# A change to a kernel

A Trainium2 kernel in raw Bass. Each change is traced through the code before it is run; then its result is given, and at the end why.

## The inputs

From the reference program:

~~~python
kernel_name = 'mk_gps_d1_gnn_r16_cf8a9a'
~~~

The reference program's inputs, by name, type and shape:

~~~text
x: float32 [6250, 256]
src: int32 [100000]
dst: int32 [100000]
L0_gnn_W1: float32 [256, 256]
L0_gnn_b1: float32 [256]
L0_gnn_W2: float32 [256, 256]
L0_gnn_b2: float32 [256]
L0_mix_Wq: float32 [256, 256]
L0_mix_Wkv: float32 [512, 256]
L0_mix_Wproj: float32 [256, 256]
L0_mix_bproj: float32 [256]
L0_ffn_Wr: float32 [256, 8]
L0_ffn_br: float32 [8]
L0_ffn_ln_g: float32 [8, 256]
L0_ffn_ln_b: float32 [8, 256]
L0_ffn_W1: float32 [8, 256, 1024]
L0_ffn_b1: float32 [8, 1024]
L0_ffn_W2: float32 [8, 1024, 256]
L0_ffn_b2: float32 [8, 256]
~~~

## The kernel

This version passes the check below. Parts that the changes do not touch are left out, as marked.

~~~python
import concourse.bass as bass
from concourse import mybir
from contextlib import ExitStack
F32 = mybir.dt.float32
F32R = mybir.dt.float32r
I32 = mybir.dt.int32
U16 = mybir.dt.uint16
BF16 = mybir.dt.bfloat16
ALU = mybir.AluOpType
ACT = mybir.ActivationFunctionType
AX = mybir.AxisListType
DVE_ENGINE, PE_ENGINE, SP_ENGINE = mybir.EngineType.DVE, mybir.EngineType.PE, mybir.EngineType.SP
P = 128
N, D, E = 6250, 256, 100000
NT = -(-N // P)
# ... lines 16 to 23 left out
CODE = 1 << 13
# ... lines 25 to 28 left out
SG = -(-STEPS // P)
# ... lines 30 to 34 left out
HEADS, HD = 8, 32
NX, HID = 8, 1024
KC = D // P
HC = HID // P
TS = 256
FT = (2 * N + NX * (TS - 1)) // TS
SC = FT * TS // P
DUMP = FT * TS
FAR = 1 << 13
assert N <= FAR
WIDE = KC * HID + HC * D
O_W2 = KC * HID
SPLIT = 2 * -(-NX * WIDE // (2 * NT))
SMALL = HC + 2 * KC + D
O_B1 = 0
O_G = O_B1 + HC
O_B = O_G + KC
O_B2 = O_B + KC
SP_P, SP_W = 125, 800
assert SP_P * SP_W == E
XCH = 7
XIN = NT // XCH
# ... lines 57 to 66 left out
def gps_layer(nc, x, src, dst, wqkv, wproj, bproj, gw1, gb1, gw2, gb2, wr, br, wide, vectors, out):
    whole = ExitStack()
    sems = {}
    def sem(name):
        if name not in sems:
            sems[name] = nc.alloc_semaphore(name=name)
        return sems[name]
# ... lines 74 to 81 left out
    def sb(ctx, name, shape, dt=F32):
        return ctx.enter_context(nc.sbuf_tensor(name, shape, dt))
    def banks(ctx, n):
        return [ctx.enter_context(nc.psum_tensor(f"{ctx_name[0]}_bank{i}", [P, 512], F32)) for i in range(n)]
# ... lines 86 to 91 left out
    e_dst = dram("edges_dst", [ET * P, 1], I32)
    e_src = dram("edges_src", [ET * P, 1], I32)
    tab_d = dram("step_words", [3, SG * P, 2], U16)
    table = [dram(f"rows_layer{i}", [n * P, D], F32) for i, n in enumerate((NT, NT))]
    rows_x = dram("rows_x", [1 + NT * P, DX], F32)
    w_hi = dram("w_hi", [P, NT * SPLIT], F32)
    w_lo = dram("w_lo", [P, NT * SPLIT], F32)
# ... lines 99 to 107 left out
    with whole, nc.allow_non_contiguous_dma("a few columns of one word"):
        node = sb(whole, "node", [P, BLOCKS, D])
        ident = sb(whole, "ident", [P, P])
        ones = sb(whole, "ones", [P, P])
# ... lines 112 to 120 left out
        slot_row = sb(whole, "slot_row", [P, SC], I32)
        slot_sum = sb(whole, "slot_sum", [P, SC], I32)
        slot_pick = sb(whole, "slot_pick", [P, SC, 2])
        which_i = sb(whole, "which_i", [1, FT], I32)
        acc_ctx = ExitStack()
# ... lines 126 to 131 stand in the diff
        dloc = sb(steps_ctx, "dloc", [P, SG * P])
        srcs = sb(steps_ctx, "srcs", [P, ET], I32)
        words = sb(steps_ctx, "words", [3, SG * P, 2], U16)
# ... lines 135 to 144 left out
        pre_ctx = ExitStack()
        first = sb(pre_ctx, "first", [P, SG], I32)
# ... lines 147 to 153 left out
        padd = sb(pre_ctx, "padd", [1, EPAD], I32)
        pads = sb(pre_ctx, "pads", [1, EPAD], I32)
# ... lines 156 to 164 left out
        def load_x(eng, c):
            n = XCH - (c == XIN - 1)
            eng.dma_start(node[:, c * XCH:c * XCH + n, :],
                          x[c * XCH * P:(c * XCH + n) * P, :].rearrange("(t p) d -> p t d", p=P)).then_inc(sem(f"x_in{c}"), 16)
        with ExitStack() as ph:
            ctx_name[0] = "order"
            d_pm = sb(ph, "d_pm", [SP_P, SP_W + 1], I32)
            s_pm = sb(ph, "s_pm", [SP_P, SP_W], I32)
            b_i = sb(ph, "b_i", [SP_P, SP_W + 1], I32)
# ... lines 174 to 178 left out
            rank_i = sb(ph, "rank_i", [SP_P, SP_W], I32)
            tri = sb(ph, "tri", [P, P])
            bcur = sb(ph, "bcur", [SP_P, 1])
            base = sb(ph, "base", [SP_P, 1])
# ... lines 183 to 186 left out
            with nc.Block() as block:
                @block.sync
                def _(sp):
                    sp.dma_start(d_pm[:, 0:SP_W], dst.rearrange("(p w) -> p w", w=SP_W)).then_inc(sem("dpm"), 16)
                    sp.wait_ge(sem("edge_mem"), 4)
                    with nc.allow_non_contiguous_dma("one word per row of edges"):
                        sp.dma_start(d_pm[0:SP_P - 1, SP_W:SP_W + 1],
                                     dst.rearrange("(p w) -> p w", w=SP_W)[1:SP_P, 0:1]).then_inc(sem("dpm_next"), 16)
                        first_of_tiles(sp, dst, "first")
                    sp.dma_start(e_dst[0:E, :].rearrange("(a b) o -> a (b o)", a=32),
                                 dst.rearrange("(a b) -> a b", a=32)).then_inc(sem("copy_d"), 16)
                    sp.dma_start(e_dst[E:ET * P, :].rearrange("n o -> o n"), padd[:, :]).then_inc(sem("copy_d"), 16)
                    sp.dma_start(e_src[0:E, :].rearrange("(a b) o -> a (b o)", a=32),
                                 src.rearrange("(a b) -> a b", a=32)).then_inc(sem("copy_s"), 16)
                    sp.dma_start(e_src[E:ET * P, :].rearrange("n o -> o n"), pads[:, :]).then_inc(sem("copy_s"), 16)
                @block.scalar
                def _(a):
                    a.wait_ge(sem("dpm"), 16)
                    load_x(a, 0)
                @block.gpsimd
                def _(pool):
                    pool.memset(ones[:, :], 1.0).then_inc(sem("consts"), 1)
# ... lines 209 to 212 left out
                    pool.iota(iota_n[:, :], pattern=[[1, P]], base=0, channel_multiplier=0,
                              allow_small_or_imprecise_dtypes=True).then_inc(sem("consts"), 1)
                    pool.iota(tile_no[:, :], pattern=[[P, SG]], base=0, channel_multiplier=1,
                              allow_small_or_imprecise_dtypes=True).then_inc(sem("consts"), 1)
                    pool.wait_ge(sem("consts"), 7)
                    pool.affine_select(out=ident[:, :], in_=ident[:, :], compare_op=ALU.not_equal, fill=1.0, base=0,
                                       pattern=[[-1, P]], channel_multiplier=1).then_inc(sem("consts"), 1)
                    pool.affine_select(out=tri[:, :], in_=ones[:, :], compare_op=ALU.is_gt, fill=0.0, base=0,
                                       pattern=[[1, P]], channel_multiplier=-1).then_inc(sem("consts"), 1)
                    pool.affine_select(out=valid[:, :], in_=valid[:, :], compare_op=ALU.is_gt, fill=0.0, base=N,
                                       pattern=[[-P, NT]], channel_multiplier=-1).then_inc(sem("consts"), 1)
                    pool.affine_select(out=hmask[:, :, :], in_=hmask[:, :, :], compare_op=ALU.is_ge, fill=0.0, base=0,
                                       pattern=[[P, KC], [-HD, HEADS]], channel_multiplier=1).then_inc(sem("consts"), 1)
                    pool.affine_select(out=tile_no[:, :], in_=tile_no[:, :], compare_op=ALU.is_gt, fill=float(PAD_DST), base=ET,
                                       pattern=[[-P, SG]], channel_multiplier=-1).then_inc(sem("consts"), 1)
                    pool.wait_ge(sem("consts"), 12)
                    pool.affine_select(out=hmask[:, :, :], in_=hmask[:, :, :], compare_op=ALU.is_gt, fill=0.0, base=HD,
                                       pattern=[[-P, KC], [HD, HEADS]], channel_multiplier=-1).then_inc(sem("consts"), 1)
                    pool.tensor_copy(ident_b[:, :], ident[:, :]).then_inc(sem("consts"), 1)
                    pool.memset(ones_b[:, :], 1.0).then_inc(sem("consts"), 1)
                    pool.iota(iota_s[:, :], pattern=[[1, SG * P]], base=0, channel_multiplier=0,
                              allow_small_or_imprecise_dtypes=True).then_inc(sem("prep_c"), 1)
                    pool.iota(s_no[:, :], pattern=[[P, SG]], base=0, channel_multiplier=1,
                              allow_small_or_imprecise_dtypes=True).then_inc(sem("prep_c"), 1)
                    pool.iota(s_no2[:, :, :], pattern=[[P, 2], [GP, 4]], base=0, channel_multiplier=1,
                              allow_small_or_imprecise_dtypes=True).then_inc(sem("prep_c"), 1)
                    pool.iota(iota_k[:, :], pattern=[[1, NT]], base=0, channel_multiplier=0,
                              allow_small_or_imprecise_dtypes=True).then_inc(sem("prep_c"), 1)
                    pool.wait_ge(sem("flag"), 1)
                    unordered = pool.value_load(flag[0:1, 0:1], min_val=0, max_val=1)
                    with pool.If(unordered > 0):
# ... lines 244 to 247 left out
                        with pool.Fori(0, SP_W) as j:
                            pool.tensor_copy(b_i[:, 0:1], rank_i[:, bass.ds(j, 1)]).then_inc(sem("ord_col"), 1)
                            pool.tensor_copy(b_i[:, 1:2], d_pm[:, bass.ds(j, 1)]).then_inc(sem("ord_col"), 1)
                            pool.tensor_copy(b_i[:, 2:3], s_pm[:, bass.ds(j, 1)]).then_inc(sem("ord_col"), 1)
# ... lines 252 to 263 left out
                def _(v):
# ... lines 265 to 280 left out
                    with v.If(unordered > 0):
# ... lines 282 to 287 left out
                        with v.Fori(0, NT) as b:
# ... lines 289 to 295 left out
                            v.tensor_tensor(shift[:, :], ps[0][0:SP_P, 0:1], base[:, :], ALU.add).then_inc(sem("ord2"), 1)
# ... lines 297 to 300 left out
                            v.tensor_tensor(base[:, :], base[:, :], ps[1][0:SP_P, 0:1], ALU.add).then_inc(sem("ord2"), 1)
# ... lines 302 to 305 left out
                def _(t):
                    t.wait_ge(sem("consts"), 15)
                    t.wait_ge(sem("viol"), 1)
                    t.matmul(ps[0][0:1, 0:1], viol[:, :], ones[0:SP_P, 0:1], start=True, stop=True).then_inc(sem("viol_sum"), 1)
                    t.wait_ge(sem("flag"), 1)
                    unordered = t.value_load(flag[0:1, 0:1], min_val=0, max_val=1)
                    with t.If(unordered > 0):
                        with t.Fori(0, NT) as b:
                            t.wait_ge(sem("ord_tot"), b + 1)
                            t.matmul(ps[0][0:SP_P, 0:1], tri[0:SP_P, 0:SP_P], viol[:, :], start=True, stop=True)
                            t.matmul(ps[1][0:SP_P, 0:1], ones[0:SP_P, 0:SP_P], viol[:, :], start=True, stop=True).then_inc(sem("ord_sum"), 1)
# ... lines 317 to 319 left out
        with ExitStack() as ph:
# ... lines 321 to 323 left out
            before = sb(ph, "before", [P, SG, SG * P], BF16)
# ... lines 325 to 360 left out
            with nc.Block() as block:
                @block.sync
                def _(sp):
# ... lines 364 to 377 left out
                    sp.dma_start(node[0:TAIL, NT - 1, :], x[(NT - 1) * P:N, :]).then_inc(sem("x_last"), 16)
# ... lines 379 to 391 left out
                    for c in range(XIN):
                        sp.wait_ge(sem("scaled_v"), (c + 1) * len(SCALE_V))
                        sp.wait_ge(sem("scaled_a"), (c + 1) * len(SCALE_A))
                        sp.dma_start(table[0][c * XCH * P:(c + 1) * XCH * P, :].rearrange("(t p) d -> p t d", p=P),
                                     accv[:, c * XCH:(c + 1) * XCH, :]).then_inc(sem("tab0"), 16)
                    sp.wait_ge(sem("tab0"), XIN * 16)
                @block.gpsimd
                def _(pool):
                    pool.wait_ge(sem("copy_d"), 32)
                    for g in range(SG):
                        pool.wait_ge(sem("t_i"), g + 1)
                        at = bass.IndirectOffsetOnAxis(ap=t_i[:, g:g + 1], axis=0)
                        pool.indirect_dma_start(rows_i[:, 0, g, :], None, e_dst_rows, at).then_inc(sem("rows_d"), 16)
                    pool.wait_ge(sem("counted"), 2)
                    pool.memset(acc[:, NT * D:BLOCKS * D], 0.0).then_inc(sem("acc_tail"), 1)
                @block.vector
                def _(v):
# ... lines 409 to 412 left out
                    def tiles_before(g):
                        lo = max(g - 1, 0) * P
                        v.tensor_scalar(before[:, g, lo:SG * P], iota_s[:, lo:SG * P], tb[:, g:g + 1], None,
                                        ALU.is_ge).then_inc(sem("before"), 1)
# ... lines 417 to 503 left out
                def _(t):
                    for s in range(SG):
                        t.wait_ge(sem("before"), s + 1)
# ... lines 507 to 555 left out
                def _(a):
                    load_x(a, 1)
                    for j, (lo, hi) in enumerate(ROW_COLS):
                        a.wait_ge(sem("z_i"), j + 1)
                        a.activation(dloc[:, lo:hi], ps_dst[:, lo:hi], ACT.Copy).then_inc(sem("dloc"), 1)
                    a.wait_ge(sem("hi_i"), 1)
                    a.activation(hi_b[:, :], hi_i[:, :], ACT.Copy).then_inc(sem("hi_b"), 1)
                    a.wait_ge(sem("rows_s"), 32)
                    n = ET % P
                    a.activation(rows_f[:, 0:SG - 1, :], rows_i[:, 1, 0:SG - 1, :], ACT.Copy).then_inc(sem("rows_f"), 1)
                    a.activation(rows_f[0:n, SG - 1, :], rows_i[0:n, 1, SG - 1, :], ACT.Copy).then_inc(sem("rows_f"), 1)
                    for j, (lo, hi) in enumerate(((0, 4 * P), (4 * P, ET))):
                        a.wait_ge(sem("rows_t"), j + 3)
                        a.activation(srcs[:, lo:hi], ps_src[:, lo:hi], ACT.Copy).then_inc(sem("srcs"), 1)
                    a.wait_ge(sem("var"), 1)
                    a.activation(rstd0[:, :], rstd0[:, :], ACT.Sqrt).then_inc(sem("std"), 1)
                    count_out(a, 0, 64, P, lambda to, of: a.activation(to, of, ACT.Copy))
                    count_out(a, 1, 160, GP, lambda to, of: a.activation(to, of, ACT.Copy))
                    a.wait_ge(sem("cnt_tp"), 2)
                    a.wait_ge(sem("cnt_t"), 1)
                    a.activation(cnt_t[0:GP - P, 1, :, :].rearrange("p g d -> p (g d)"), ps_tp[1][0:GP - P, :], ACT.Copy
                                 ).then_inc(sem("cnt_t"), 1)
                    a.wait_ge(sem("deg"), 1)
                    a.activation(deg[:, :], ps_deg, ACT.Sqrt, bias=ones[:, 0:1]).then_inc(sem("std"), 1)
                    a.wait_ge(sem("by"), 2)
                    for c in range(XIN):
                        for k in SCALE_A:
                            i = c * XCH + k
                            a.activation(accv[:, i, :], node[:, i, :], ACT.Identity, scale=by_x[:, i:i + 1], bias=by_1[:, i:i + 1]
                                         ).then_inc(sem("scaled_a"), 1)
# ... lines 586 to 594 left out
        def steps_until_free(n):
            _, regs = nc.values_load_multi_w_load_instructions(
# ... lines 597 to 618 left out
        def blocks_of(s):
            _, regs = nc.values_load_multi_w_load_instructions(
# ... lines 621 to 623 left out
        def tiles_of(s):
            _, regs = nc.values_load_multi_w_load_instructions(
# ... lines 626 to 628 left out
        def step_add(v, layer, s, block):
            if s > 0:
                v.wait_ge(sem(f"added{layer}"), s)
            to = acc[:, bass.ds(block, D)]
            v.tensor_tensor(to, to, step_bank(layer, s), ALU.add).wait_op(sem(f"summed{layer}"), s + 1, "sem-ge"
# ... lines 634 to 715 left out
        with ExitStack() as ph:
# ... lines 717 to 729 left out
            with nc.Block() as block:
                @block.sync
                def _(sp):
                    tiles_here(sp, 0)
                    for c in range(0, NT, 2):
                        n = min(2, NT - c)
                        sp.wait_ge(sem("c_u0"), c + n)
                        sp.dma_start(table[1][c * P:(c + n) * P, :].rearrange("(h p) d -> p h d", p=P),
                                     accv[:, c:c + n, :]).then_inc(sem("tab1"), 16)
                    sp.wait_ge(sem("tab1"), PAIRS * 16)
                @block.gpsimd
                def _(pool):
                    gathers(pool, 0, rows)
                @block.scalar
                def _(a):
                    def one(i, is_first):
                        if not is_first:
                            a.wait_ge(sem("m_xt_ps"), i)
                        a.activation(xc[:, :], tile(node, i), ACT.Identity, scale=rstd0[:, bass.ds(i, 1)],
                                     bias=nmr0[:, bass.ds(i, 1)]).then_inc(sem("m_xc"), 1)
                        a.wait_ge(sem("m_xt_ps"), i + 1)
                        a.activation(xt[:, :, :].rearrange("p c n -> p (c n)"), ps_t[:, 0:KC * P], ACT.Copy
                                     ).then_inc(sem("m_xt"), 1)
                        a.wait_ge(sem("m_qkv"), i + 1)
                        if not is_first:
                            a.wait_ge(sem("m_k"), i)
                        a.activation(eq[:, :], ps_q[:, :], ACT.Exp).then_inc(sem("m_exp"), 1)
                        if not is_first:
                            a.wait_ge(sem("m_kv"), i)
                        a.activation(vv[:, :], ps_v[:, 0:D], ACT.Copy).then_inc(sem("m_v"), 1)
                    for i in range(NT):
                        one(i, i == 0)
                    a.wait_ge(sem("c_const0"), 3)
                    for k in range(NT + 3):
                        tail_copy(a, 0, k, to_t, aggt)
                        if k == 1:
                            a.wait_ge(sem("ctx_w"), 1)
                            a.activation(ctx_q[:, :, :].rearrange("p c o -> p (c o)"), ps_c[:, :], ACT.Copy
                                         ).then_inc(sem("ctx_s"), 1)
                        tail_exp(a, 0, k - 2, zz, ez)
                        if 0 <= k - 3 < NT:
                            c = k - 3
                            a.wait_ge(sem("c_h0"), c + 1)
                            a.activation(accv[:, c, :], accv[:, c, :], ACT.Identity, scale=dis[:, c:c + 1],
                                         bias=ndis[:, c:c + 1]).then_inc(sem("c_u0"), 1)
                @block.vector
                def _(v):
# ... lines 777 to 812 left out
                @block.tensor
                def _(t):
# ... lines 815 to 817 left out
                    def between(i, k):
# ... lines 819 to 826 left out
                        if k == 3:
# ... lines 828 to 831 left out
                            for lo, n, to in ((0, 2 * D, ps_q), (2 * D, D, ps_v)):
                                for c in range(KC):
                                    ins = t.matmul(to[:, 0:n], xt[:, c, :], w_qkv[:, c, lo:lo + n],
                                                   start=(c == 0), stop=(c == KC - 1))
                            ins.then_inc(sem("m_qkv"), 1)
                        if k == 13:
                            t.wait_ge(sem("m_k"), i + 1)
                            t.wait_ge(sem("m_v"), i + 1)
                            for c in range(KC):
                                t.matmul(ps_c[:, c * P:(c + 1) * P], vv[:, c * P:(c + 1) * P], qk[:, c * P:(c + 1) * P],
                                         start=False, stop=False, skip_group_check=True)
                                ins = t.matmul(ps_k[:, c:c + 1], qk[:, c * P:(c + 1) * P], valid[:, bass.ds(i, 1)],
# ... lines 844 to 856 left out
                        if k == 3:
                            t.wait_ge(sem("ctx_s"), 1)
                        tail_tensor(t, 0, k, to_t, to_z, aggt)
# ... lines 860 to 865 stand in the diff
            ctx_name[0] = "l1"
            rows = sb(ph, "rows1", [P, ROWS, D])
            rows_flat = rows[:, :, :].rearrange("p r d -> p (r d)")
            sel = sb(ph, "sel1", [P, SELS, P])
# ... lines 870 to 883 left out
            with nc.Block() as block:
                @block.sync
                def _(sp):
                    tiles_here(sp, 1)
                    for c in range(XIN):
                        n = XCH - (c == XIN - 1)
                        sp.wait_ge(sem("c_u1"), (c + 1) * XCH)
                        sp.dma_start(out[c * XCH * P:(c * XCH + n) * P, :].rearrange("(t p) d -> p t d", p=P),
                                     node[:, c * XCH:c * XCH + n, :]).then_inc(sem("f_sums"), 16)
                    sp.dma_start(out[(NT - 1) * P:N, :], node[0:TAIL, NT - 1, :]).then_inc(sem("f_sums"), 16)
# ... lines 894 to 899 stand in the diff
                        if not is_first:
                            a.wait_ge(sem("a_xadd"), i)
                        if i < NT - 1:
                            a.dma_start(xb[:, :], x[i * P:(i + 1) * P, :]).then_inc(sem("a_x"), 16)
                        else:
                            a.wait_ge(sem("a_xzero"), 1)
                            a.dma_start(xb[0:TAIL, :], x[i * P:N, :]).then_inc(sem("a_x"), 16)
                        if not is_first:
                            a.wait_ge(sem("w_lo"), i)
                        a.dma_start(wraw[:, :], wide[:, i * SPLIT:(i + 1) * SPLIT]).then_inc(sem("w_raw"), 16)
                    def one(i, is_first):
# ... lines 911 to 913 left out
                        if not is_first:
                            a.wait_ge(sem("w_lo"), i)
                            for to, of in ((w_hi, whi), (w_lo, wlo)):
                                a.dma_start(to[:, (i - 1) * SPLIT:i * SPLIT], of[:, :].bitcast(F32)).then_inc(sem("w_st"), 16)
# ... lines 918 to 924 left out
                        a.activation(whi[:, :], wraw[:, :], ACT.Copy).then_inc(sem("w_hi"), 1)
# ... lines 926 to 934 left out
                    a.wait_ge(sem("w_lo"), NT)
                    for to, of in ((w_hi, whi), (w_lo, wlo)):
                        a.dma_start(to[:, (NT - 1) * SPLIT:NT * SPLIT], of[:, :].bitcast(F32)).then_inc(sem("w_st"), 16)
# ... lines 938 to 949 left out
                def _(v):
# ... lines 951 to 953 left out
                    def between(i, k):
# ... lines 955 to 970 left out
                        if k == 11:
                            v.wait_ge(sem("w_hi"), i + 1)
                            v.tensor_tensor(wlo[:, :], wraw[:, :], whi[:, :].bitcast(F32), ALU.subtract
                                            ).then_inc(sem("w_lo"), 1)
# ... lines 975 to 997 left out
                def _(t):
# ... lines 999 to 1028 left out
                    def tail(k):
                        tail_tensor(t, 1, k, to_t, to_z, aggt)
                        if k == 6:
                            t.wait_ge(sem("a_mix"), NT)
                            for c in range(KC):
                                ins = t.matmul(ps_l[:, NT * NX:(NT + 1) * NX], ones[:, :], w_r[:, c, :],
# ... lines 1035 to 1049 left out
                                ins = t.transpose(ps_xt[:, j * P:(j + 1) * P], node[:, c, j * P:(j + 1) * P], ident[:, :])
                            ins.then_inc(sem("f_t"), 1)
                    tensor_steps(t, 1, between, tail)
                    for k in range(IN_TAIL, NT + 8):
# ... lines 1054 to 1066 stand in the diff
            lo_c = sb(ph, "lo_c", [P, XIN, 2, XCH], BF16)
            nmr = sb(ph, "nmr", [P, NT])
            slot_any = sb(ph, "slot_any", [P, SC])
            mean2, gap, sq = (sb(ph, f"{n}f", [P, NT]) for n in ("mean2", "gap", "sq"))
            mean_f, var_f = sb(ph, "mean_f", [P, NT]), sb(ph, "var_f", [P, NT])
            rstd = sb(ph, "rstdf", [P, NT])
# ... lines 1073 to 1084 stand in the diff
            top = sb(ph, "top", [P, 2, NT])
            small = sb(ph, "small", [P, NT])
            gap_w, one_w = sb(ph, "gap_w", [P, NT]), sb(ph, "one_w", [P, NT])
            tot = sb(ph, "tot", [P, NX, NT])
            incl = sb(ph, "incl", [P, NX, NT])
# ... lines 1090 to 1096 stand in the diff
            ps_z, ps_a, ps_b = bk[0:2], bk[2], bk[3]
            with nc.Block() as block:
                @block.sync
                def _(sp):
                    sp.dma_start(rows_x[0:1, :], acc[0:1, (BLOCKS - 2) * D:(BLOCKS - 2) * D + DX]).then_inc(sem("f_rows"), 16)
                    sp.wait_ge(sem("f_w"), 3)
                    for c in range(XIN):
                        sp.wait_ge(sem("f_xn2"), (c + 1) * XCH)
# ... lines 1105 to 1137 stand in the diff
                    a.activation(rstd[:, :], rstd[:, :], ACT.Sqrt).then_inc(sem("f_std"), 1)
                    a.wait_ge(sem("f_var"), 2)
                    a.activation(both[:, :], both[:, :], ACT.Sqrt).then_inc(sem("f_std"), 1)
                    a.wait_ge(sem("f_nmr"), 1)
                    a.wait_ge(sem("c_u1"), NT)
                    a.wait_ge(sem("f_rows"), 16)
                    for i in range(NT):
                        if i == WEIGHTS_AT:
                            a.wait_ge(sem("f_gap"), 1)
                            a.activation(gap_w[:, :], gap_w[:, :], ACT.Exp).then_inc(sem("f_exp"), 1)
                        a.activation(xnv[:, i, 0:D], node[:, i, :], ACT.Identity, scale=both[:, i:i + 1], bias=nmr[:, i:i + 1]
                                     ).then_inc(sem("f_xn2"), 1)
                @block.tensor
                def _(t):
                    t.wait_ge(sem("f_m"), 1)
                    t.wait_ge(sem("f_c"), 8)
                    m = ec[:, :, :].rearrange("p t e -> p (t e)")
                    t.matmul(ps_a[:, 0:NT * NX], tri_b[:, :], m, start=True, stop=True)
                    t.matmul(ps_b[:, 0:NT * NX], ones_w[:, :], m, start=True, stop=True).then_inc(sem("f_cnt"), 1)
                    for c in range(XIN):
                        t.wait_ge(sem("f_hot"), c * 3 + 3)
                        for k in range(XCH):
                            for j in range(2):
                                ins = t.matmul(ps_z[j][:, 0:SC], lo_hot[c % 2][:, :, j * XCH + k], hi_id[c % 2][:, :, j * XCH + k],
                                               start=(c == 0 and k == 0), stop=(c == XIN - 1 and k == XCH - 1),
                                               skip_group_check=True)
                        ins.then_inc(sem("f_inv"), 1)
                @block.vector
                def _(v):
# ... lines 1167 to 1198 left out
                    v.wait_ge(sem("f_c"), 10)
# ... lines 1200 to 1223 left out
                    link(v, "f_v", v.tensor_tensor_scan(incl[:, :, :].rearrange(flat), keep[:, :, :].rearrange(flat),
                                                        tot[:, :, :].rearrange(flat), 0.0, ALU.mult, ALU.add))
                    link(v, "f_v", v.tensor_scalar(n_f[:, :], incl[:, :, NT - 1], float(TS - 1), None, ALU.add))
                    link(v, "f_v", v.tensor_copy(n_i[:, :], n_f[:, :]))
                    link(v, "f_v", v.tensor_scalar(n_i[:, :], n_i[:, :], -TS, None, ALU.bitwise_and))
                    link(v, "f_v", v.tensor_copy(n_f[:, :], n_i[:, :]))
                    link(v, "f_v", v.tensor_tensor_scan(st[:, :], one8[:, :], n_f[:, :], 0.0, ALU.mult, ALU.add))
                    link(v, "f_v", v.tensor_tensor(st[:, :], st[:, :], n_f[:, :], ALU.subtract))
                    link(v, "f_v", v.tensor_tensor(ge[:, :, :], st[0:1, None, :].to_broadcast([1, FT, NX]),
                                                   starts[:, :, None].to_broadcast([1, FT, NX]), ALU.is_le))
                    link(v, "f_v", v.tensor_reduce(which[:, :], ge[:, :, :], AX.X, ALU.add))
                    v.tensor_scalar(which_i[:, :], which[:, :], 1.0, float(-1), ALU.mult, ALU.add).then_inc(sem("f_which"), 1)
# ... lines 1236 to 1239 left out
                    for j in range(2):
# ... lines 1241 to 1243 left out
                        link(v, "f_v", v.tensor_tensor(pos_i[:, j, :], small[:, :], dumpp[:, j, :], ALU.add))
                    link(v, "f_v", v.tensor_scalar(hi_i[:, :, :], pos_i[:, :, :], 7, None, ALU.arith_shift_right))
                    chunked = "p c j k -> p j c k"
                    v.tensor_copy(hi_c[:, :, :, :].rearrange(chunked), hi_i[:, :, :].rearrange("p j (c k) -> p j c k", k=XCH)
                                  ).then_inc(sem("f_hi"), 1)
                    link(v, "f_v", v.tensor_scalar(lo_i[:, :, :], pos_i[:, :, :], P - 1, None, ALU.bitwise_and))
                    v.tensor_copy(lo_c[:, :, :, :].rearrange(chunked), lo_i[:, :, :].rearrange("p j (c k) -> p j c k", k=XCH)
                                  ).then_inc(sem("f_hi"), 1)
                    v.wait_ge(sem("f_hi"), 2)
                    v.wait_ge(sem("f_tags"), 4)
                    for c in range(XIN):
                        if c >= 2:
                            v.wait_ge(sem("f_inv"), c - 1)
                        def every(of, n):
                            return of[:, c, None, :, :].rearrange("p o j k -> p o (j k)").to_broadcast([P, n, 2 * XCH])
                        hi, lo = hi_id[c % 2][:, :, :], lo_hot[c % 2][:, :, :]
                        v.tensor_tensor(hi, places[:, 0:SC, :], every(hi_c, SC), ALU.is_equal).then_inc(sem("f_hot"), 1)
                        v.tensor_tensor(lo, places[:, :, :], every(lo_c, P), ALU.is_equal).then_inc(sem("f_hot"), 1)
                        v.wait_ge(sem("f_hot"), c * 3 + 1)
                        v.tensor_tensor(hi, hi, every(code_c, SC), ALU.mult).then_inc(sem("f_hot"), 1)
                    v.wait_ge(sem("f_inv"), XIN)
                    for j in range(2):
                        v.tensor_scalar(slot_pick[:, :, j], ps_z[j][:, 0:SC], 0.0, None, ALU.not_equal).then_inc(sem("f_pick"), 1)
                    link(v, "f_v", v.tensor_copy(slot_any[:, :], ps_z[0][:, 0:SC]))
                    link(v, "f_v", v.tensor_tensor(any_b[:, :], slot_any[:, :], ps_z[1][:, 0:SC], ALU.add))
                    link(v, "f_v", v.tensor_scalar(slot_row[:, :], any_b[:, :].bitcast(U16), float(CODE), 0.0, ALU.subtract, ALU.max))
                    link(v, "f_v", v.tensor_scalar(slot_any[:, :], slot_row[:, :], 0.0, float(2 * FAR), ALU.is_equal, ALU.mult))
                    link(v, "f_v", v.scalar_tensor_tensor(slot_sum[:, :], slot_row[:, :], -1.0, slot_any[:, :], ALU.add, ALU.add))
        logit_ctx.close()
# ... lines 1273 to 1281 stand in the diff
            g_row = [sb(ph, f"g_row{i}", [P, 2], I32) for i in range(2)]
            g_sum = [sb(ph, f"g_sum{i}", [P, 2], I32) for i in range(2)]
            xe = sb(ph, "xe", [P, KC, TS])
            xh = sb(ph, "xh", [P, KC, TS], F32R)
            xl = sb(ph, "xl", [P, KC, TS], F32R)
            hr = sb(ph, "hr", [P, 4, TS])
            hh = [sb(ph, f"hhi{i}", [P, HC, TS], F32R) for i in range(2)]
            hl = [sb(ph, f"hlo{i}", [P, HC, TS], F32R) for i in range(2)]
# ... lines 1290 to 1292 left out
            ps_y = ph.enter_context(nc.psum_tensor("ps_y", [P, 2, 2, D], F32))
            def pairs(eng, body, peeled=1):
                body(0, 0, True, False)
                body(1, 1, True, False)
                with eng.Fori(1, FT // 2 - peeled) as n:
                    body(n * 2, 0, False, False)
                    body(n * 2 + 1, 1, False, False)
                for n in range(FT - 2 * peeled, FT):
                    body(n, n % 2, False, n == FT - 1)
            def three(t, to, a, b, first, last):
                t.matmul(to, a[0], b[0], start=first, stop=False)
                t.matmul(to, a[0], b[1], start=False, stop=False)
                return t.matmul(to, a[1], b[0], start=False, stop=last)
# ... lines 1306 to 1336 stand in the diff
                                sp.nop(nofuse=True)
                                sp.sem_inc(sem(f"load_{2 + q}"), 48)
                    pairs(sp, one)
                @block.scalar
                def _(a):
                    def scaled(n, q, is_first):
                        a.wait_ge(sem(f"load_{q}"), (n - q) * 24 + 48)
                        a.wait_ge(sem("e_t"), n + 1)
                        if not (is_first and q == 0):
                            a.wait_ge(sem("e_xs"), n * 2)
                        for c in range(KC):
                            a.activation(xe[:, c, :], ps_x[:, c * TS:(c + 1) * TS], ACT.Identity,
                                         scale=vec[q][:, O_G + c:O_G + c + 1], bias=vec[q][:, O_B + c:O_B + c + 1]
                                         ).then_inc(sem("e_xe"), 1)
                    def one(n, q, is_first, is_last):
                        for m in range(HC):
                            a.wait_ge(sem("e_h"), n * HC + m + 1)
                            if not (is_first and q == 0 and m < 4):
                                a.wait_ge(sem("e_hs"), (n * HC + m - 3) * 2)
                            a.activation(hr[:, m % 4, :], ps_h[m % 4][:, 0:TS], ACT.Gelu,
                                         bias=vec[q][:, O_B1 + m:O_B1 + m + 1]).then_inc(sem("e_g"), 1)
                        if not is_last:
                            scaled(n + 1, 1 - q, is_first and q == 0)
                    scaled(0, 0, True)
                    pairs(a, one)
                @block.vector
                def _(v):
# ... lines 1364 to 1370 left out
                    def one(n, q, is_first, is_last):
# ... lines 1372 to 1382 left out
                        v.wait_ge(sem(f"load_{2 + q}"), (n - q) * 24 + 48)
# ... lines 1384 to 1399 left out
                def _(pool):
                    def gather(n, q, is_first):
                        if not is_first:
                            pool.wait_ge(sem("e_t"), n - 1)
                        pool.tensor_copy(g_row[q][:, :], slot_row[:, bass.ds(n * 2, 2)]).then_inc(sem("e_row"), 1)
# ... lines 1405 to 1417 left out
                    def one(n, q, is_first, is_last):
# ... lines 1419 to 1425 left out
                        pool.tensor_copy(g_sum[q][:, :], slot_sum[:, bass.ds(n * 2, 2)]).then_inc(sem("e_sum"), 1)
                        pool.wait_ge(sem("e_sum"), n + 1)
                        pool.wait_ge(sem("e_ys"), n + 1)
                        pool.nop(nofuse=True)
                        for h in range(2):
                            pool.indirect_dma_start(out, bass.IndirectOffsetOnAxis(ap=g_sum[q][:, h:h + 1], axis=0),
                                                    ys[q][:, h, :], None, bounds_check=N - 1, oob_is_err=False,
# ... lines 1433 to 1438 left out
                    for h in range(2):
                        pool.wait_ge(sem(f"e_add{h}"), FT * 16)
                @block.tensor
                def _(t):
                    def transposes(n, q, is_first):
# ... lines 1444 to 1446 left out
                        for h in range(2):
                            for c in range(KC):
                                ins = t.transpose(ps_x[:, c * TS + h * P:c * TS + (h + 1) * P],
                                                  xr[q][:, h, c * P:(c + 1) * P], ident[:, :])
                        ins.then_inc(sem("e_t"), 1)
                    def one(n, q, is_first, is_last):
                        t.wait_ge(sem("e_xs"), n * 2 + 2)
                        t.wait_ge(sem(f"load_{q}"), (n - q) * 24 + 48)
                        for m in range(HC):
                            if not (is_first and q == 0 and m < 4):
                                t.wait_ge(sem("e_g"), n * HC + m - 3)
                            for c in range(KC):
                                at = slice(c * HID + m * P, c * HID + (m + 1) * P)
                                ins = three(t, ps_h[m % 4][:, 0:TS], (wh[q][:, at], wl[q][:, at]),
# ... lines 1461 to 1464 left out
                        t.wait_ge(sem(f"load_{2 + q}"), (n - q) * 24 + 48)
                        if not (is_first and q == 0):
                            t.wait_ge(sem("e_yb"), n * 2)
                        for h in range(2):
                            for m in range(HC):
                                if h == 0:
                                    t.wait_ge(sem("e_hs"), (n * HC + m) * 2 + 2)
                                at = slice(O_W2 + m * D, O_W2 + (m + 1) * D)
                                t.matmul(ps_y[:, h, :, :], hh[q][:, m, h * P:(h + 1) * P], whl[q][:, :, at],
                                         start=(m == 0), stop=False)
                                ins = t.matmul(ps_y[:, h, 0, :], hl[q][:, m, h * P:(h + 1) * P], wh[q][:, at],
                                               start=False, stop=(m == HC - 1))
# ... lines 1477 to 1482 stand in the diff
    wide = np.concatenate([
        f["L0_ffn_W1"].reshape(NX, KC, P, HID).transpose(2, 0, 1, 3).reshape(P, NX, KC * HID),
        f["L0_ffn_W2"].reshape(NX, HC, P, D).transpose(2, 0, 1, 3).reshape(P, NX, HC * D),
    ], axis=2).reshape(P, NX * WIDE)
    vectors = np.concatenate([
# ... lines 1488 to 1491 left out
    ], axis=2).reshape(P, NX * SMALL)
    return {
# ... lines 1494 to 1498 left out
        "wide": np.pad(wide, ((0, 0), (0, NT * SPLIT - NX * WIDE))), "vectors": vectors,
    }
def kernel(**inputs):
# ... lines 1502 to 1508 left out
    out = nc.dram_tensor("out", (N, D), F32, kind="ExternalOutput").ap()
# ... lines 1510 to 1512 left out
~~~

## The check

Each version is built for the chip and then run in the instruction-level simulator with its race detector on. The run must end, and the outputs must be finite and agree with the reference within bounds. A version can fail by a data race, a semaphore race, a deadlock, NaN or inf, wrong values, a read of memory that it has not written, or a refusal by the build. The simulator fills memory that was never written with NaN and refuses most reads of bytes that still belong to an earlier tile. The race detector takes semaphore waits and drains, with what follows from them, as order. Queue order serves between TensorE's matmuls and transposes, except in the row-tile case below; on another engine it does not order a compute instruction's write after an earlier compute instruction's read, whatever the distance. It also counts as data races, when nothing orders them, two engines on one PSUM bank and 32-partition quadrant, reads included; two matmuls from different row tiles of one tiling mode into one bank and quadrant; and two Pool instructions in which different Q7 cores both read or both write the same 16 partitions, the cores being counted from each operand's start partition. A wait on an engine's compute instruction covers its earlier compute instructions. Most reads of SBUF or PSUM bytes last written under another tensor's name are refused, padding included.

## Change 1, to the kernel above

~~~diff
--- before.py
+++ after.py
@@ -126,6 +126,16 @@
         acc = sb(acc_ctx, "acc", [P, BLOCKS * D])
         accv = acc[:, :].rearrange("p (t d) -> p t d", d=D)
         stat_f = sb(acc_ctx, "stat_f", [P, NT, 6])
+        places = sb(acc_ctx, "places", [P, P, 2 * XCH], BF16)
+        code_i = sb(acc_ctx, "code_i", [P, NT], I32)
+        code_c = sb(acc_ctx, "code_c", [P, XIN, 2, XCH], BF16)
+        tri = sb(acc_ctx, "trif", [P, P])
+        tri_b, ones_w = sb(acc_ctx, "tri_b", [P, P], BF16), sb(acc_ctx, "ones_w", [P, P], BF16)
+        rev = sb(acc_ctx, "rev", [P, NX])
+        keep = sb(acc_ctx, "keep", [P, NX, NT])
+        dumpp = sb(acc_ctx, "dumpp", [P, 2, NT])
+        starts = sb(acc_ctx, "starts", [1, FT])
+        one8 = sb(acc_ctx, "one8", [P, NX])
         xnv = acc[:, 0:NT * DX].rearrange("p (t d) -> p t d", d=DX)
         steps_ctx = ExitStack()
         iota_n = sb(steps_ctx, "iota_n", [P, P])
@@ -860,6 +870,17 @@
                     tensor_steps(t, 0, between, tail)
                     for k in range(IN_TAIL, NT + 2):
                         tail(k)
+        def first_half(sp, q, to_w, to_v, e):
+            for to, of in ((to_w[:, 0, :], w_hi), (to_w[:, 1, :], w_lo)):
+                sp.dma_start(to[:, 0:O_W2].bitcast(F32), of[:, bass.ds(e * WIDE, O_W2)]
+                             ).then_inc(sem(f"load_{q}"), 16)
+            sp.dma_start(to_v[:, 0:O_B2], vectors[:, bass.ds(e * SMALL, O_B2)]).then_inc(sem(f"load_{q}"), 16)
+        def second_half(sp, q, to_w, to_v, e):
+            for to, of in ((to_w[:, 0, :], w_hi), (to_w[:, 1, :], w_lo)):
+                sp.dma_start(to[:, O_W2:WIDE].bitcast(F32), of[:, bass.ds(e * WIDE + O_W2, WIDE - O_W2)]
+                             ).then_inc(sem(f"load_{2 + q}"), 16)
+            sp.dma_start(to_v[:, O_B2:SMALL], vectors[:, bass.ds(e * SMALL + O_B2, D)]
+                         ).then_inc(sem(f"load_{2 + q}"), 16)
         logit_ctx = ExitStack()
         ps_l = logit_ctx.enter_context(nc.psum_tensor("logits", [P, 512], F32))
         with ExitStack() as ph:
@@ -894,6 +915,30 @@
                 @block.gpsimd
                 def _(pool):
                     gathers(pool, 1, rows)
+                    pool.iota(rev[:, :], pattern=[[-1, NX]], base=NX, channel_multiplier=0,
+                              allow_small_or_imprecise_dtypes=True).then_inc(sem("f_c"), 1)
+                    pool.iota(starts[:, :], pattern=[[TS, FT]], base=0, channel_multiplier=0,
+                              allow_small_or_imprecise_dtypes=True).then_inc(sem("f_c"), 1)
+                    pool.memset(keep[:, :, :], 1.0).then_inc(sem("f_c"), 1)
+                    pool.memset(one8[:, :], 1.0).then_inc(sem("f_c"), 1)
+                    pool.iota(dumpp[:, :, :], pattern=[[P, 2], [0, NT]], base=DUMP, channel_multiplier=1,
+                              allow_small_or_imprecise_dtypes=True).then_inc(sem("f_c"), 1)
+                    pool.affine_select(out=tri[:, :], in_=ones[:, :], compare_op=ALU.is_gt, fill=0.0, base=0,
+                                       pattern=[[1, P]], channel_multiplier=-1).then_inc(sem("f_c"), 1)
+                    pool.memset(ones_w[:, :], 1.0).then_inc(sem("f_c"), 1)
+                    pool.iota(code_i[:, :], pattern=[[P, NT]], base=CODE + 1, channel_multiplier=1).then_inc(sem("f_tags"), 1)
+                    pool.iota(places[:, :, :], pattern=[[1, P], [0, 2 * XCH]], base=0, channel_multiplier=0,
+                              allow_small_or_imprecise_dtypes=True).then_inc(sem("f_tags"), 1)
+                    pool.wait_ge(sem("f_tags"), 2)
+                    for j in range(2):
+                        pool.tensor_copy(code_c[:, :, j, :].bitcast(U16), code_i[:, :].rearrange("p (c k) -> p c k", k=XCH)
+                                         ).then_inc(sem("f_tags"), 1)
+                    pool.wait_ge(sem("f_c"), 7)
+                    pool.tensor_copy(tri_b[:, :], tri[:, :]).then_inc(sem("f_c"), 1)
+                    pool.affine_select(out=keep[:, :, :], in_=keep[:, :, :], compare_op=ALU.not_equal, fill=0.0, base=0,
+                                       pattern=[[0, NX], [1, NT]], channel_multiplier=0).then_inc(sem("f_c"), 1)
+                    pool.affine_select(out=dumpp[:, :, :], in_=dumpp[:, :, :], compare_op=ALU.is_ge, fill=0.0, base=-N,
+                                       pattern=[[0, 2], [P, NT]], channel_multiplier=1).then_inc(sem("f_c"), 1)
                 @block.scalar
                 def _(a):
                     def loads(i, is_first):
@@ -1054,13 +1099,13 @@
                         tail(k)
         steps_ctx.close()
         retire(*[n for n in sems if not n.startswith("slot_")])
+        ahead_ctx = ExitStack()
+        whl0 = ahead_ctx.enter_context(nc.sbuf_tensor("whl0", [P, 2, WIDE], F32R, side="right"))
+        vec0 = ahead_ctx.enter_context(nc.sbuf_tensor("vec0", [P, SMALL], F32, side="right"))
         with ExitStack() as ph:
             ctx_name[0] = "route"
             lo_hot = [sb(ph, f"lo_hot{q}", [P, P, 2 * XCH], BF16) for q in range(2)]
             hi_id = [sb(ph, f"hi_id{q}", [P, SC, 2 * XCH], BF16) for q in range(2)]
-            places = sb(ph, "places", [P, P, 2 * XCH], BF16)
-            code_i = sb(ph, "code_i", [P, NT], I32)
-            code_c = sb(ph, "code_c", [P, XIN, 2, XCH], BF16)
             any_b = sb(ph, "any_b", [P, SC], BF16)
             pos_i, hi_i, lo_i = (sb(ph, n, [P, 2, NT], I32) for n in ("pos_i", "hi_i", "lo_i"))
             hi_c = sb(ph, "hi_c", [P, XIN, 2, XCH], BF16)
@@ -1073,12 +1118,6 @@
             both = sb(ph, "both", [P, NT])
             w_sum = sb(ph, "w_sum", [P, NX])
             lg = sb(ph, "lg", [P, NT, NX])
-            tri = sb(ph, "trif", [P, P])
-            tri_b, ones_w = sb(ph, "tri_b", [P, P], BF16), sb(ph, "ones_w", [P, P], BF16)
-            rev = sb(ph, "rev", [P, NX])
-            keep = sb(ph, "keep", [P, NX, NT])
-            dumpp = sb(ph, "dumpp", [P, 2, NT])
-            starts = sb(ph, "starts", [1, FT])
             ea, eb = (sb(ph, f"route_{n}", [P, NT, NX]) for n in "ab")
             ec = sb(ph, "route_c", [P, NT, NX], BF16)
             oh = [sb(ph, f"oh{i}", [P, NT, NX]) for i in range(2)]
@@ -1090,7 +1129,6 @@
             n_f = sb(ph, "n_f", [P, NX])
             n_i = sb(ph, "n_i", [P, NX], I32)
             st = sb(ph, "st", [P, NX])
-            one8 = sb(ph, "one8", [P, NX])
             ge = sb(ph, "ge", [1, FT, NX])
             which = sb(ph, "which", [1, FT])
             bk = banks(ph, 4)
@@ -1105,33 +1143,11 @@
                         sp.dma_start(rows_x[1 + c * XCH * P:1 + (c + 1) * XCH * P, :].rearrange("(t p) d -> p t d", p=P),
                                      xnv[:, c * XCH:(c + 1) * XCH, :]).then_inc(sem("f_rows"), 16)
                     sp.wait_ge(sem("f_sums"), (XIN + 1) * 16)
+                    sp.wait_ge(sem("f_which"), 1)
+                    e = sp.value_load(which_i[0:1, 0:1], min_val=0, max_val=NX - 1)
+                    first_half(sp, 0, whl0, vec0, e)
+                    second_half(sp, 0, whl0, vec0, e)
                     sp.wait_ge(sem("f_rows"), (XIN + 1) * 16)
-                @block.gpsimd
-                def _(pool):
-                    pool.iota(rev[:, :], pattern=[[-1, NX]], base=NX, channel_multiplier=0,
-                              allow_small_or_imprecise_dtypes=True).then_inc(sem("f_c"), 1)
-                    pool.iota(starts[:, :], pattern=[[TS, FT]], base=0, channel_multiplier=0,
-                              allow_small_or_imprecise_dtypes=True).then_inc(sem("f_c"), 1)
-                    pool.memset(keep[:, :, :], 1.0).then_inc(sem("f_c"), 1)
-                    pool.memset(one8[:, :], 1.0).then_inc(sem("f_c"), 1)
-                    pool.iota(dumpp[:, :, :], pattern=[[P, 2], [0, NT]], base=DUMP, channel_multiplier=1,
-                              allow_small_or_imprecise_dtypes=True).then_inc(sem("f_c"), 1)
-                    pool.affine_select(out=tri[:, :], in_=ones[:, :], compare_op=ALU.is_gt, fill=0.0, base=0,
-                                       pattern=[[1, P]], channel_multiplier=-1).then_inc(sem("f_c"), 1)
-                    pool.memset(ones_w[:, :], 1.0).then_inc(sem("f_c"), 1)
-                    pool.iota(code_i[:, :], pattern=[[P, NT]], base=CODE + 1, channel_multiplier=1).then_inc(sem("f_tags"), 1)
-                    pool.iota(places[:, :, :], pattern=[[1, P], [0, 2 * XCH]], base=0, channel_multiplier=0,
-                              allow_small_or_imprecise_dtypes=True).then_inc(sem("f_tags"), 1)
-                    pool.wait_ge(sem("f_tags"), 2)
-                    for j in range(2):
-                        pool.tensor_copy(code_c[:, :, j, :].bitcast(U16), code_i[:, :].rearrange("p (c k) -> p c k", k=XCH)
-                                         ).then_inc(sem("f_tags"), 1)
-                    pool.wait_ge(sem("f_c"), 7)
-                    pool.tensor_copy(tri_b[:, :], tri[:, :]).then_inc(sem("f_c"), 1)
-                    pool.affine_select(out=keep[:, :, :], in_=keep[:, :, :], compare_op=ALU.not_equal, fill=0.0, base=0,
-                                       pattern=[[0, NX], [1, NT]], channel_multiplier=0).then_inc(sem("f_c"), 1)
-                    pool.affine_select(out=dumpp[:, :, :], in_=dumpp[:, :, :], compare_op=ALU.is_ge, fill=0.0, base=-N,
-                                       pattern=[[0, 2], [P, NT]], channel_multiplier=1).then_inc(sem("f_c"), 1)
                 @block.scalar
                 def _(a):
                     a.wait_ge(sem("f_var"), 1)
@@ -1273,9 +1289,9 @@
         acc_ctx.close()
         with ExitStack() as ph:
             ctx_name[0] = "ffn"
-            whl = [sb(ph, f"whl{i}", [P, 2, WIDE], F32R) for i in range(2)]
+            whl = [whl0, sb(ph, "whl1", [P, 2, WIDE], F32R)]
             wh, wl = [w[:, 0, :] for w in whl], [w[:, 1, :] for w in whl]
-            vec = [sb(ph, f"vec{i}", [P, SMALL]) for i in range(2)]
+            vec = [vec0, sb(ph, "vec1", [P, SMALL])]
             xr = [sb(ph, f"xr{i}", [P, 2, DX]) for i in range(2)]
             w_two = sb(ph, "w_two", [P, 2, 2])
             w_slot = [sb(ph, f"w_slot{i}", [P, 2]) for i in range(2)]
@@ -1306,31 +1322,23 @@
             with nc.Block() as block:
                 @block.sync
                 def _(sp):
-                    def first_half(q, e):
-                        for to, of in ((wh[q], w_hi), (wl[q], w_lo)):
-                            sp.dma_start(to[:, 0:O_W2].bitcast(F32), of[:, bass.ds(e * WIDE, O_W2)]
-                                         ).then_inc(sem(f"load_{q}"), 16)
-                        sp.dma_start(vec[q][:, 0:O_B2], vectors[:, bass.ds(e * SMALL, O_B2)]).then_inc(sem(f"load_{q}"), 16)
-                    def second_half(q, e):
-                        for to, of in ((wh[q], w_hi), (wl[q], w_lo)):
-                            sp.dma_start(to[:, O_W2:WIDE].bitcast(F32), of[:, bass.ds(e * WIDE + O_W2, WIDE - O_W2)]
-                                         ).then_inc(sem(f"load_{2 + q}"), 16)
-                        sp.dma_start(vec[q][:, O_B2:SMALL], vectors[:, bass.ds(e * SMALL + O_B2, D)]
-                                     ).then_inc(sem(f"load_{2 + q}"), 16)
                     def one(n, q, is_first, is_last):
                         e = sp.value_load(which_i[0:1, bass.ds(n, 1)], min_val=0, max_val=NX - 1)
                         if is_first:
-                            first_half(q, e)
-                            second_half(q, e)
+                            if q == 1:
+                                sp.wait_ge(sem("rows_0"), 32)
+                                sp.nop(nofuse=True)
+                                first_half(sp, q, whl[q], vec[q], e)
+                                second_half(sp, q, whl[q], vec[q], e)
                         else:
                             was = sp.value_load(which_i[0:1, bass.ds(n - 2, 1)], min_val=0, max_val=NX - 1)
                             sp.wait_ge(sem("e_g"), n * HC - HC)
                             sp.nop(nofuse=True)
                             with sp.If(e - was > 0):
-                                first_half(q, e)
+                                first_half(sp, q, whl[q], vec[q], e)
                                 sp.wait_ge(sem("e_y"), n - 1)
                                 sp.wait_ge(sem("e_yb"), n * 2 - 2)
-                                second_half(q, e)
+                                second_half(sp, q, whl[q], vec[q], e)
                             with sp.Else():
                                 sp.sem_inc(sem(f"load_{q}"), 48)
                                 sp.wait_ge(sem("e_y"), n - 1)
@@ -1477,6 +1485,7 @@
                         ins.then_inc(sem("e_y"), 1)
                     transposes(0, 0, True)
                     pairs(t, one)
+        ahead_ctx.close()
 def _layout(inputs):
     import numpy as np
     f = {k: np.ascontiguousarray(v) for k, v in inputs.items()}
~~~

### Trace

1. The diff, hunk by hunk.
 - Hunk 1 allocates `places`, `code_i`, `code_c`, `tri` ("trif"), `tri_b`, `ones_w`, `rev`, `keep`, `dumpp`, `starts` and `one8` in `acc_ctx`.
 - Hunk 2 defines `first_half` and `second_half` at function level, on `load_q` and `load_{2+q}`.
 - Hunk 3 appends the constant builders to the l1 Pool stream, after `gathers(pool, 1, rows)`. They use sems `f_c` and `f_tags`.
 - Hunk 4 allocates `whl0` and `vec0` on the right side before the route phase, and drops three route allocations.
 - Hunks 5 and 6 drop the other route allocations.
 - Hunk 7 makes SP load expert 0 in the route phase after `f_which`, and removes the route Pool block.
 - Hunk 8 sets `whl = [whl0, whl1]` and `vec = [vec0, vec1]`.
 - Hunk 9: in the ffn, n=0 loads nothing, and n=1 waits for `rows_0` ≥ 32 first.
 - Hunk 10 closes `ahead_ctx`.

2. Counts on the moved constants. `f_c`: rev, starts, keep, one8, dumpp, tri and ones_w make 7, which meets `pool.wait_ge(sem("f_c"), 7)`. Then tri_b, keep and dumpp make 10. PE waits for 8 and DVE for 10. `f_tags`: code_i and places make 2, and two copies make 4, which meets `v.wait_ge(sem("f_tags"), 4)`. PE's 8 may be met by tri_b alone, because it is the eighth increment on the Pool queue; this is the same list as before. The counts agree.

3. Does `retire(*[n for n in sems if not n.startswith("slot_")])` wipe `f_c` and `f_tags`, which now exist before it? The body of `retire` is left out. One printed witness: `f_sums` is incremented only in l1, XIN = 7 DMAs plus the tail one, so 8·16 = 128. Route's SP waits for `(XIN + 1) * 16` = 128 on that name after the same retire. `c_u1` is likewise incremented in l1 and waited for in route. Names with counts carried across the retire are therefore in use, but the unseen body might treat some names apart. This stays open as a possible hang, not a shown one.

4. Load counts. Expert 0: `first_half(sp, 0, ...)` has two weight DMAs and one vector DMA, 48 on `load_0`; `second_half` puts 48 on `load_2`. The ffn at n=0, q=0 waits for (0-0)·24+48 = 48. At n=2 the wait is 96, and either branch adds 48. At n=1, q=1 the wait is 48 on `load_1`, loaded in the ffn. At the last n, FT = (12500+2040)//256 = 56, so n=55 and q=1: 54·24+48 = 1344 = 28·48, and q=1 has 28 trips. Agrees.

5. Value of e. SP waits for `f_which` ≥ 1, which the write of `which_i` increments, and then loads element 0. `which_i` belongs to `whole`. The order holds. Size of the early pair: `whl0` is 2·4096·4 = 32768 bytes and `vec0` is SMALL = 8+4+256 = 268 words, 1072 bytes. The full sum cannot be formed from the printed allocations. The stores of `w_hi` and `w_lo` are issued in l1; the lines that wait for `w_st` are not printed.

6. Now each operand name in the moved Pool block, and what Python binds it to at that point. `gps_layer` is one function, and a `with` does not open a scope. Hunk 1 sets `tri = sb(acc_ctx, "trif", [P, P])`. Later, in the order phase, comes the untouched line `tri = sb(ph, "tri", [P, P])`. That rebinds the same local name. Before the change the route phase bound `tri` to "trif" again directly before its use; hunk 5 removes that line. Is there another binding between order and l1? The printed lines hold none.

7. So in l1 `pool.affine_select(out=tri[:, :], in_=ones[:, :], ...)` writes the order phase's tensor "tri", 128 partitions × 512 bytes, whose `ExitStack` has ended. "trif" is never written. The nested function reads the variable when the block is traced, which is after the rebinding.

8. Whose bytes are they in l1? In the order phase the stack was whole, acc, steps, pre, then `d_pm` (801·4 = 3204 bytes), `s_pm` (3200), `b_i` (3204), left-out lines, `rank_i` (3200), then "tri". Its start is thus at least 12.8 KB above the base of that phase, plus whatever `pre_ctx` held. The l1 phase stands on whole, acc and steps, and begins with `rows1`, ROWS slots of 1024 bytes each, then `sel1`, SELS slots of P entries, then others, among them `whi` and `wlo` at SPLIT = 2·335 = 670 words each. ROWS and SELS are not printed. These large rings begin where the earlier stack's phase buffers lay, so a stale 512-byte block some 13 KB or more up falls most probably in a live l1 ring.

9. Is that write ordered against the live use? If the block is in `rows1`: Pool issued the last gathers, whose DMAs write the slots, and PE reads them in its last steps. Between `gathers(pool, 1, rows)` and the affine_select the printed lines hold only `f_c` work and no wait for those completions or reads. Issue of a DMA is not its completion; the Trainium skill's DMA page gives only the completion semaphore as order. If it is in `sel1`, DVE writes and PE reads continue with no wait by Pool. If it is in `whi` or `wlo`, the Activation queue's DMAs, ACT and DVE use them equally unordered. The body of `gathers` is left out, and a final wait there could order one part of this, though none would be needed by the old code, where Pool's stream ended there.

10. Would the result instead be a refused read? PE reading a slot last written under "tri" would be refused, or would give wrong numbers. That needs a later read, while the unordered write conflicts already with the pending DMA or the readers when it executes. `tri_b` itself is copied from stale `tri` after `f_c` ≥ 7; if nothing else overwrote the bytes, its values would even be right. Passing needs the old block to lie above everything l1 holds.

11. Other names: `places`, `code_i`, `code_c`, `rev`, `keep`, `dumpp`, `starts`, `one8`, `tri_b` and `ones_w` have no second binding in the printed lines. `valid` and `ident` are untouched. The helpers take `sp` as a parameter and use `to_w[:, 0, :]`, the same slices as before. At n=1 the wait for `rows_0` ≥ 32 is for the first gather of rows, two DMAs' worth; it comes from the Pool queue, which does not wait for SP's expert 1 in the printed lines.

12. Weighing. The rebound `tri` is certain from the printed lines: Pool writes a freed tensor's bytes while l1 is running. The overlap with live l1 buffers is very likely, and no wait orders it. Ranked behind it are a refused read of the same bytes, then a hang if the retire drops `f_c`. The forecast is a data race between the Pool affine_select and the users of an l1 buffer.

Verdict before the run: it fails with a data race (chance of passing: 8 in 100).

### Result

The version failed with a data race.

~~~text
RaceCondition: Single-core race (core 0)
WRITE(tri) without proper synchronization with prior op READ(sel1) which is PE instruction #3084, but this WRITE is only synchronized with PE instructions through #3075.
Prior Instruction I-56995 :  PE Matmult wait:S[here1]>=R[PE_tmp_load_words_56870] out=[dt.float32@l1_bank0_set:[[512, 128], [1, 256]]] in=[dt.float32@rows1_set:R[PE_tmp_56993][[8192, 128], [1, 256]], dt.float32@sel1_set+256:[[1536, 128], [1, 128]]] start_tensor_calc=True stop_tensor_calc=True tile_size=(128, 128) tile_position=(0, 0)  update:S[summed1]++1
Current Instruction I-36592 :  PL TensorScalarAffineSelect out=[dt.float32@tri_set:[[128, 128], [1, 128]]] in=[R[Pool_zero], dt.float32@ones_set:[[128, 128], [1, 128]]] base=0 pattern=[[1, 128]] channel_multiplier=-1 compare_op=AluOpType.is_gt fill_value=nan  update:S[f_c]++1
~~~

## Trying a fix

Steps 6, 7 and 9 found it: `tri` was rebound, so Pool's I-36592 writes the closed "tri", over `sel1` bytes that PE's #3084 reads while order reaches only #3075. The repair must give "trif" a name of its own in its binding and both Pool uses.

~~~diff
--- before.py
+++ after.py
@@ -130,5 +130,5 @@
         code_i = sb(acc_ctx, "code_i", [P, NT], I32)
         code_c = sb(acc_ctx, "code_c", [P, XIN, 2, XCH], BF16)
-        tri = sb(acc_ctx, "trif", [P, P])
+        tri_f = sb(acc_ctx, "trif", [P, P])
         tri_b, ones_w = sb(acc_ctx, "tri_b", [P, P], BF16), sb(acc_ctx, "ones_w", [P, P], BF16)
         rev = sb(acc_ctx, "rev", [P, NX])
@@ -924,5 +924,5 @@
                     pool.iota(dumpp[:, :, :], pattern=[[P, 2], [0, NT]], base=DUMP, channel_multiplier=1,
                               allow_small_or_imprecise_dtypes=True).then_inc(sem("f_c"), 1)
-                    pool.affine_select(out=tri[:, :], in_=ones[:, :], compare_op=ALU.is_gt, fill=0.0, base=0,
+                    pool.affine_select(out=tri_f[:, :], in_=ones[:, :], compare_op=ALU.is_gt, fill=0.0, base=0,
                                        pattern=[[1, P]], channel_multiplier=-1).then_inc(sem("f_c"), 1)
                     pool.memset(ones_w[:, :], 1.0).then_inc(sem("f_c"), 1)
@@ -935,5 +935,5 @@
                                          ).then_inc(sem("f_tags"), 1)
                     pool.wait_ge(sem("f_c"), 7)
-                    pool.tensor_copy(tri_b[:, :], tri[:, :]).then_inc(sem("f_c"), 1)
+                    pool.tensor_copy(tri_b[:, :], tri_f[:, :]).then_inc(sem("f_c"), 1)
                     pool.affine_select(out=keep[:, :, :], in_=keep[:, :, :], compare_op=ALU.not_equal, fill=0.0, base=0,
                                        pattern=[[0, NX], [1, NT]], channel_multiplier=0).then_inc(sem("f_c"), 1)
~~~

Pool now writes "trif", which `acc_ctx` keeps allocated through l1 and route, so `sel1` is no longer touched and `tri_b` is copied from it after `f_c` reaches 7. The order phase keeps its own `tri`. No count or allocation changes. What may remain hidden is a rebinding of another moved name in left-out lines, the treatment of `f_c` and `f_tags` by `retire`, or the order of the early expert loads. These weigh less than the evidence for a pass. Chance of passing: 77 in 100.

The patched version passed the check.

The pass confirms that the race is gone and that `f_c`, `f_tags` and the early expert loads hold in the simulator; the patched version was not run on a chip. The patch cures the fault: the write goes to allocated memory of its own. It adds no wait and gives up no part of the change. Renaming the order phase's `tri` with its uses would also separate the two, but lines left out there might use the name.

## Why change 1 failed

The rule is Python's name binding, in the code: a `with` block opens no scope in `gps_layer`, and a nested function looks a name up when its block is traced. The later binding therefore wins over the one in `acc_ctx`. Before the change, a fresh binding directly before use, in a phase after l1, protected the same instruction.

A chip would be exposed too: the Trainium skill's overview says engines run in parallel and unsynchronised access to the same memory is a real hazard. If the write lands after the slot has been filled and before the matmul reads it, the matmul takes words of the triangle where the two overlap in place of its selection matrix (not run).

The trace in hindsight. The forecast was right, and by the right cause. Steps 6 and 7 decided it, and both hold: the second binding of `tri` and the removed third one.

Step 8's placement was a guess, because the `pre_ctx` total, ROWS and SELS are not printed; the message settles it as `sel1`. Step 9 rested on the left-out body of `gathers`; the message shows that the PE reads are ordered only in part.

Step 3's doubt about `retire` and step 5's open space sum and `w_st` wait are settled for the simulator: the patched version keeps all three. Step 10's refused read was never reached. Its last sentence was too strict: the old block could also lie in an l1 buffer whose last use is ordered before the write.

To carry over. When an allocation is moved earlier in one long Python function, search for every other binding of that name between the new place and each use, nested blocks included. A deleted rebinding can leave the name on a closed phase's tensor.
